# A change to a kernel

A Trainium2 kernel in raw Bass. Each change is traced through the code before it is run; then its result is given, and at the end why.

## The inputs

From the reference program:

~~~python
kernel_name = 'mk_gnn_resnorm_d1_gnn_r8_5acdc9'
~~~

The reference program's inputs, by name, type and shape:

~~~text
x: float32 [12500, 256]
src: int32 [200000]
dst: int32 [200000]
L0_gnn_Wk: float32 [256, 256]
L0_gnn_bk: float32 [256]
L0_gnn_Wq: float32 [256, 256]
L0_gnn_bq: float32 [256]
L0_gnn_Wv: float32 [256, 256]
L0_gnn_bv: float32 [256]
L0_gnn_Wa: float32 [256, 256]
L0_gnn_ba: float32 [256]
L0_gnn_rel_att: float32 [8, 32, 32]
L0_gnn_rel_msg: float32 [8, 32, 32]
L0_gnn_rel_pri: float32 [8]
L0_gnn_skip: float32 []
~~~

## The kernel

This version passes the check below. Parts that the changes do not touch are left out, as marked.

~~~python
from contextlib import ExitStack
import math
import concourse.bass as bass
from concourse import mybir
ALU = mybir.AluOpType
ACT = mybir.ActivationFunctionType
AX = mybir.AxisListType
F32 = mybir.dt.float32
BF16 = mybir.dt.bfloat16
I32 = mybir.dt.int32
P = 128
G = 15
C = P * G
R3 = 3
BIG = 1e30
EPS = 1e-5
PAIRS = [(g, min(2, G - g)) for g in range(0, G, 2)]
NQ = len(PAIRS)
FOURS = [(g, min(4, G - g)) for g in range(0, G, 4)]
NT = len(FOURS)
PRE = 5
class Tile2:
    def __init__(self, turn, off):
        self.turn, self.off, self.par = turn, off, off % 2
    def done(self, per=1, credit=0, back=0):
        return self.turn * (2 * per) + ((self.off + 1) * per + credit - back)
    def landed(self, per=16):
        return self.turn * per + (self.off // 2 + 1) * per
    def next(self):
        return Tile2(self.turn, self.off + 1)
class Chunk:
    def __init__(self, turn, off):
        self.turn, self.off, self.slot = turn, off, off % R3
    def at(self, per=1, j=None):
        return self.turn * (R3 * per) + ((self.off + PRE) * per + (per if j is None else j))
    def landed(self, per=16, ahead=0):
        return self.turn * per + (self.off // R3 + 1 + ahead) * per
    def number(self):
        return self.turn * R3 + self.off
    def plus(self, k):
        return Chunk(self.turn, self.off + k)
def gnn_program(nc, x, src, dst, Wk, bk, Wq, bq, Wv, bv, Wa, ba, rel_att, rel_msg, rel_pri, skip, out):
    N, D = x.shape
    E = src.shape[0]
    H, DK, _ = rel_att.shape
# ... lines 46 to 52 left out
    SM = R3 * ((W + JX + 2) // R3)
# ... lines 54 to 58 left out
    EP = 2 + E + TAIL
    NPAIR = -(-N // (2 * P))
    PL = NPAIR // 2
    assert NPAIR == 2 * PL + 1
    KC = 3 * G + 2
    with ExitStack() as ctx:
        def sb(name, shape, dt=F32):
            return ctx.enter_context(nc.sbuf_tensor(name, shape, dt))
# ... lines 67 to 70 left out
        res_dram = nc.dram_tensor("res_rows", (N + P, D), F32, kind="Internal").ap()
# ... lines 72 to 75 left out
        bank = [ctx.enter_context(nc.psum_tensor(f"bank{i}", [P, 512], F32)) for i in range(8)]
        ps_q = bank[0:3]
        ps_agg = bank[3]
        ps_oh = bank[4:6]
        ps_small = bank[6]
        ps_wf = bank[7]
        TAILT = ps_small[0:H, 0:P]
# ... lines 83 to 89 stand in the diff
        SLOT = G * KP
        def on_kv(slot, first, shape, dt=F32):
            steps, run = [], 1
            for n in reversed(shape[1:]):
                steps.insert(0, [run, n])
                run *= n
            if dt == BF16:
                whole = bass.AP(kv, slot * SLOT + first, [[R3 * SLOT, shape[0]], [1, run // 2]]).bitcast(BF16)
                return whole.rearrange("p (a b c) -> p a b c", a=shape[1], b=shape[2])
            ap = bass.AP(kv, slot * SLOT + first, [[R3 * SLOT, shape[0]]] + steps)
# ... lines 100 to 116 left out
        iota_w = on_kv(1, 6500, [P, P])
        padi = on_kv(2, 0, [16, 2 * (TAIL // 16)], I32)
        xt = on_kv(2, 2700, [P, 2, 2, D])
        xT = on_kv(2, 3724, [P, 2, 512])
        kvs = on_kv(2, 4748, [P, 2, 2, 2 * D])
        res = on_kv(2, 6796, [P, 2, 2, D]) if 6796 + 1024 <= SLOT else on_kv(1, 6700, [P, 2, 2, D])
# ... lines 123 to 129 stand in the diff
        bkv = sb("bkv", [P, 2 * D])
        wq = sb("wq", [P, 2, D])
        bq_w = sb("bq_w", [P, D])
        wa = sb("wa", [P, 2, D])
        ba_w = sb("ba_w", [P, D])
        skc = sb("skc", [P, 5])
        thr = sb("thr", [P, 4])
        ones = sb("ones", [P, P])
# ... lines 138 to 153 left out
        table_b = sb("table_b", [KC, G, P], BF16)
# ... lines 155 to 160 left out
        codes = sb("codes", [P, KC], BF16)
        codesT = sb("codesT", [KC, R3, P], BF16)
        onehot = sb("onehot", [P, G, P])
# ... lines 164 to 170 left out
        mlc = sb("mlc", [P, 2, H])
        mlT = sb("mlT", [H, R3, 2 * P])
# ... lines 173 to 198 left out
        consts = sem("consts")
# ... lines 200 to 202 left out
        dve_setup = sem("dve_setup")
        fold_in = sem("fold_in")
        fold_mm = sem("fold_mm")
        fold_cp = sem("fold_cp")
# ... lines 207 to 211 left out
        x_in = [sem("x_in0"), sem("x_in1")]
# ... lines 213 to 223 left out
        res_sum = sem("res_sum")
        res_out = [sem("res_out0"), sem("res_out1")]
# ... lines 226 to 232 left out
        def event(name, per=1, first=0):
            s = sem(name)
            prefill.append((s, (first + PRE) * per))
            return s
        u_rdy = event("u_rdy")
        sq_rdy = event("sq_rdy")
        hi_rdy = event("hi_rdy")
# ... lines 240 to 246 stand in the diff
        same_rdy = event("same_rdy")
        msk_rdy = event("msk_rdy")
        run_rdy = event("run_rdy")
        one_rdy = event("one_rdy")
        mlc_rdy = event("mlc_rdy")
        mlT_cp = event("mlT_cp")
        q_edge = event("q_edge", NQ)
        q_used = event("q_used", NQ)
        tail_rdy = event("tail_rdy")
        tail_T = event("tail_T")
        across_rdy = event("across_rdy")
        carry_T = event("carry_T")
        d_rdy = event("d_rdy")
        ex_rdy = event("ex_rdy")
        w_rdy = event("w_rdy", NT)
        agg_done = event("agg_done", NT, -1)
        acc_rdy = event("acc_rdy", 1, -1)
        carry_out = event("carry_out", 16, 0)
        carry_in = event("carry_in", 32, 0)
        tn_rdy = event("tn_rdy", 1, -1)
        tn_T = event("tn_T", 1, -1)
# ... lines 268 to 274 stand in the diff
        def bc(ap, axis, n):
            shape = list(ap.shape)
            return ap.unsqueeze(axis).to_broadcast(shape[:axis] + [n] + shape[axis:])
        def flat(t):
            return t.rearrange("p h g -> p (h g)")
        def back(t, width, first, n, rows=None):
            return bass.AP(t, first, [[width, rows or t.shape[0]], [-1, n]])
        def turns(eng):
# ... lines 283 to 289 stand in the diff
        def rows1(t, base):
            return bass.AP(t.tensor, base, [[t.shape[1], P], [1, t.shape[1]]])
        STEP = 2 * P * D
        block = ctx.enter_context(nc.Block())
        @block.sync
        def _(sp):
# ... lines 296 to 309 left out
            sp.dma_start(skc[:, 0:1], bass.AP(skip.tensor, 0, [[0, P], [1, 1]])).then_inc(wts_in, 16)
# ... lines 311 to 325 left out
            sp.dma_start(rows1(res_dram, N * D), zero_rows).then_inc(zeros_in, 16)
            for k in range(2):
                sp.dma_start(bass.AP(q_dram.tensor, N * QW + k * (QW // 2), [[QW, P], [1, QW // 2]]),
                             zero_rows[:, 0:QW // 4].bitcast(BF16)).then_inc(zeros_in, 16)
            def load_tile(t, base):
                sp.wait_ge(x_T, t.done())
                sp.nop(nofuse=True)
# ... lines 333 to 355 stand in the diff
            for k in range(2):
                sp.wait_ge(q_out[k], 16 * (PL + 2 - k))
                sp.wait_ge(res_out[k], 16 * (PL + 2 - k))
            def load_chunk(c, s):
                first = sp.value_load(base_i[0:1, bass.ds(s, 1)], min_val=0, max_val=EP - C - 2)
                second = sp.snap(first + 1)
                rows = sp.value_load(query_i[0:1, bass.ds(s + 2, 1)], min_val=0, max_val=N * QW)
                sp.wait_ge(q_used, c.plus(-R3).at(NQ))
                sp.nop(nofuse=True)
                sp.dma_start(dst_l[:, c.slot], bass.AP(dst_pad.tensor, first, [[G, P], [1, G + 2]]))\
# ... lines 366 to 368 left out
                sp.wait_ge(q_edge, c.plus(-R3).at(NQ))
                sp.nop(nofuse=True)
                sp.dma_start(qs[:, c.slot].rearrange("p k d -> p (k d)"), rows1(q_dram, rows)).then_inc(q_in[c.slot], 16)
            def load_residual(c, s):
                rows = sp.value_load(res_i[0:1, bass.ds(s + 2, 1)], min_val=0, max_val=N * D)
                sp.wait_ge(yy_rdy, c.plus(-R3).at())
                sp.nop(nofuse=True)
                sp.dma_start(xr[:, c.slot], rows1(res_dram, rows)).then_inc(xr_in[c.slot], 16)
            def carry_sums(c, s):
                row = sp.value_load(row_i[0:1, bass.ds(s + 1, 1)], min_val=0, max_val=(P - 1) * WC)
                more = sp.snap(row + D)
                sp.wait_ge(acc_rdy, c.plus(-1).at())
# ... lines 381 to 409 left out
            sp.wait_ge(out_done, Chunk(n, -1).at(32))
            sp.nop(nofuse=True)
            sp.dma_start(out[N - P:N], last_dram[P:2 * P]).then_inc(last_out, 16)
            sp.wait_ge(idx_in[2], Chunk(n, 2).landed(32))
            sp.nop(nofuse=True)
            sp.wait_ge(q_in[2], Chunk(n, 2).landed())
# ... lines 416 to 418 left out
        def _(pool):
# ... lines 420 to 424 left out
            pool.memset(knots[:, 0:1], N).then_inc(pool_knots, 1)
            pool.memset(knots[:, 1:3], N - 1).then_inc(pool_knots, 1)
# ... lines 427 to 430 left out
            pool.memset(ones[:, :], 1.0).then_inc(consts, 1)
            after(pool.memset(ident[:, :], 0.0))
            pool.affine_select(out=ident[:, :], in_=ident[:, :], compare_op=ALU.not_equal, fill=1.0,
                               base=0, pattern=[[-1, P]], channel_multiplier=1).then_inc(consts, 1)
            pool.iota(thr[:, 0:1], pattern=[[0, 1]], base=0, channel_multiplier=P,
                      allow_small_or_imprecise_dtypes=True).then_inc(consts, 1)
            pool.iota(thr[:, 1:2], pattern=[[0, 1]], base=0, channel_multiplier=1,
                      allow_small_or_imprecise_dtypes=True).then_inc(consts, 1)
# ... lines 439 to 446 stand in the diff
            pool.iota(nu[:, :], pattern=[[-1, P]], base=P, channel_multiplier=0,
                      allow_small_or_imprecise_dtypes=True).then_inc(consts, 1)
            pool.iota(pickr[:, 0:1], pattern=[[0, 1]], base=0, channel_multiplier=1,
                      allow_small_or_imprecise_dtypes=True).then_inc(consts, 1)
            after(pool.memset(lower, 1.0))
            pool.affine_select(out=lower, in_=lower, compare_op=ALU.is_gt, fill=0.0,
                               base=0, pattern=[[1, P]], channel_multiplier=-1).then_inc(consts, 1)
            pool.memset(codes[:, :], 1.0).then_inc(consts, 1)
            for k in range(2):
                pool.wait_ge(kv_out[k], 16 * (PL + 2 - k))
                pool.wait_ge(q_out[k], 16 * (PL + 2 - k))
                pool.wait_ge(res_out[k], 16 * (PL + 2 - k))
# ... lines 459 to 461 left out
            def gather(c):
                pool.wait_ge(idx_in[c.slot], c.landed(32))
                pool.nop(nofuse=True)
                for t, (g0, gn) in enumerate(FOURS):
                    pool.wait_ge(agg_done, c.plus(-R3).at(NT, t + 1))
# ... lines 467 to 481 left out
        def _(pe):
# ... lines 483 to 487 left out
            for k in range(3):
                last = nc.tensor.matmul(bank[1 + k][:, 0:SM], cmp[:, k * P:(k + 1) * P], act_a, start=True, stop=True)
# ... lines 490 to 493 left out
            for k in range(4):
                for a in range(2):
# ... lines 496 to 500 left out
                    last = nc.tensor.matmul(bank[2 * k + 1][:, a * P:(a + 1) * P], bwide[:, k, a], r,
                                            start=True, stop=True)
                last.then_inc(fold_mm, 1)
            def transpose_x(t):
                pe.wait_ge(x_in[t.par], t.landed())
                pe.wait_ge(x_Tc, t.done())
                for j in range(2):
                    for kh in range(2):
                        last = nc.tensor.transpose(bank[t.par][:, (2 * j + kh) * P:(2 * j + kh + 1) * P],
                                                   xt[:, t.par, j, kh * P:(kh + 1) * P], ident[:, :])
                last.then_inc(x_T, 1)
            def project(t):
                pe.wait_ge(x_Tc, t.done(credit=2))
                pe.wait_ge(kv_add, t.done())
                pe.wait_ge(q_add, t.done())
                for j in range(2):
                    for kh in range(2):
                        last = nc.tensor.matmul(bank[2 + 2 * t.par + j][:, :],
                                                xT[:, t.par, (2 * j + kh) * P:(2 * j + kh + 1) * P],
                                                wkv[:, kh], start=(kh == 0), stop=(kh == 1))
                    for kh in range(2):
                        last = nc.tensor.matmul(bank[6 + t.par][:, j * D:(j + 1) * D],
                                                xT[:, t.par, (2 * j + kh) * P:(2 * j + kh + 1) * P],
                                                wq[:, kh], start=(kh == 0), stop=(kh == 1))
                last.then_inc(kv_mm, 1)
            pe.wait_ge(fold_cp, 4)
            transpose_x(Tile2(0, 0))
            with pe.Fori(0, PL) as i:
                for b in range(2):
                    transpose_x(Tile2(i, b).next())
                    project(Tile2(i, b))
            project(Tile2(PL, 0))
# ... lines 533 to 555 stand in the diff
                                            codesT[:, k.slot], start=True, stop=True)
                last.then_inc(ohT_mm, 1)
            def spread_q(k, q):
                g0, gn = PAIRS[q]
                if q == 0:
                    pe.wait_ge(q_in[k.slot], k.landed())
                if q % 2 == 0:
                    pe.wait_ge(ohT_cp, k.at(NT, q // 2 + 1))
                pe.wait_ge(q_used, k.at(NQ, q - 2))
                for g in range(g0, g0 + gn):
                    for part in range(3):
                        last = nc.tensor.matmul(ps_q[(k.slot * NQ + q) % 3][:, (g - g0) * D:(g - g0 + 1) * D],
                                                onehotT[:, k.slot, g], qs[:, k.slot, part],
                                                start=(part == 0), stop=(part == 2))
                last.then_inc(q_edge, 1)
            def tails_T(c):
                pe.wait_ge(tail_rdy, c.at())
                nc.tensor.transpose(TAILT, bmax[:, :, G - 1], ident[:, :])
                nc.tensor.transpose(HEADT, bmax[:, :, 0], ident[:, :]).then_inc(tail_T, 1)
            def carries_T(c):
                pe.wait_ge(across_rdy, c.at())
                pe.nop(nofuse=True)
                nc.tensor.transpose(CARRY[:, 0:H], xs[:, 0:P], ident[0:H, 0:H])
                nc.tensor.transpose(FIRST, xs[:, P:P + 1], ident[0:H, 0:H])
                nc.tensor.transpose(CARRY[:, H:2 * H], ys[:, 1:P + 1], ident[0:H, 0:H]).then_inc(carry_T, 1)
            def aggregate(c, t):
                g0, gn = FOURS[t]
                if t == 0:
                    pe.wait_ge(acc_rdy, c.plus(-1).at())
                pe.wait_ge(oh_cp, c.at(NT, t + 1))
                pe.wait_ge(w_rdy, c.at(NT, t + 1))
                for g in range(g0, g0 + gn):
# ... lines 588 to 595 stand in the diff
                    last = nc.tensor.transpose(WFA[:, kh * P:(kh + 1) * P], tn[:, kh * P:(kh + 1) * P], ident[:, :])
                last.then_inc(tn_T, 1)
            def finish_mm(p):
                pe.wait_ge(tT_cp, p.at())
                pe.wait_ge(yy_rdy, p.plus(-1).at())
                nc.tensor.matmul(WFB, tT[:, 0:P], wa[:, 0], start=True, stop=False)
                nc.tensor.matmul(WFB, tT[:, P:2 * P], wa[:, 1], start=False, stop=True).then_inc(y_mm, 1)
# ... lines 603 to 610 stand in the diff
                spread_q(Chunk(0, 1), q)
            n = turns(pe)
            with pe.Fori(0, n) as i:
                for b in range(R3):
                    c = Chunk(i, b)
# ... lines 616 to 641 stand in the diff
            act.wait_ge(wts_in, N_WTS)
            nc.scalar.activation(skc[:, 1:2], skc[:, 0:1], ACT.Exp, scale=-1.0).then_inc(skip_exp, 1)
            def copy_xT(t):
                act.wait_ge(x_T, t.done(credit=2))
                act.wait_ge(kv_mm, t.done())
                nc.scalar.activation(xT[:, t.par], bank[t.par][:, :], ACT.Copy).then_inc(x_Tc, 1)
            def store_tile(t, base):
                act.wait_ge(kv_add, t.done(credit=2))
                act.dma_start(rows2(kv_dram, base), kvs[:, t.par]).then_inc(kv_out[t.par], 16)
            def query_part(t, part):
                if part == 0:
                    act.wait_ge(q_add, t.done(credit=2))
                    act.wait_ge(q_out[t.par], t.landed())
                    nc.scalar.activation(qb[:, t.par, :, 0:D], qf[:, t.par], ACT.Copy).then_inc(q_hi, 1)
                else:
                    act.wait_ge(q_rest, t.done(credit=2))
                    nc.scalar.activation(qb[:, t.par, :, D:2 * D], qrest[:, t.par], ACT.Copy).then_inc(q_mid, 1)
# ... lines 659 to 678 stand in the diff
            store_q(t, (N - 2 * P) * QW)
            count = [0]
            K_ACT, STEPS0 = 0, 0
            def lapped(ins):
                count[0] += 1
                ins.then_inc(astep, 1)
# ... lines 685 to 687 left out
            def edge_codes(k, at):
                got = lapped(nc.scalar.activation(nbw[:, :], nbw_t[:, bass.ds(k.number(), 1)], ACT.Copy))
                act.wait_ge(idx_in[k.slot], k.landed(32))
                act.wait_ge(lo_rdy, k.plus(-1).at())
                settle(at, got)
                nc.scalar.activation(u[:, k.slot], dst_l[:, k.slot], ACT.Relu, scale=-1.0, bias=nbw[:, 0:1])\
                    .then_inc(u_rdy, 1)
                act.wait_ge(code_T, k.plus(-1).at())
                act.wait_ge(u_rdy, k.at())
                nc.scalar.activation(codes[:, 0:G], u[:, k.slot, 1:G + 1], ACT.Copy)
            def square_high(k):
                act.wait_ge(sq_rdy, k.at())
                nc.scalar.activation(codes[:, G:2 * G], sq[:, :], ACT.Copy).then_inc(hi_rdy, 1)
            def masks(k, at):
                act.wait_ge(same_rdy, k.at())
                nc.scalar.activation(msk[:, :], same[:, :], ACT.Copy, scale=BIG, bias=-BIG).then_inc(msk_rdy, 1)
                act.wait_ge(tail_rdy, k.plus(-R3).at())
                act.wait_ge(msk_rdy, k.at())
                inner = runs[:, k.slot, 0:H * G].rearrange("p (h g) -> p h g", h=H)[:, :, 1:G]
                nc.scalar.activation(inner, bc(msk[:, 1:G], 1, H), ACT.Copy)
                nc.scalar.activation(link[:, :], msk[:, 0:G + 1:G], ACT.Copy, bias=-BIG).then_inc(run_rdy, 1)
            def link_masks(k):
                act.wait_ge(one_rdy, k.at())
                nc.scalar.activation(mlc[:, :, :], bc(msk[:, 0:G + 1:G], 2, H), ACT.Identity, bias=one_run[:, 0:1])\
# ... lines 712 to 731 stand in the diff
                act.wait_ge(ohT_mm, k.at(NT, t + 1))
                if t == 0:
                    act.wait_ge(q_edge, k.plus(-R3).at(NQ))
                nc.scalar.activation(onehotT[:, k.slot, g0:g0 + gn].rearrange("p g k -> p (g k)"),
                                     ps[:, 0:gn * P], ACT.Relu).then_inc(ohT_cp, 1)
            def copy_sums(p):
                act.wait_ge(agg_done, p.at(NT))
                act.wait_ge(carry_out, p.at(16))
                act.wait_ge(tn_rdy, p.plus(-1).at())
                nc.scalar.activation(acc[:, :], ps_agg[:, 0:WC], ACT.Copy).then_inc(acc_rdy, 1)
            def weights(c):
                act.wait_ge(d_rdy, c.at())
                nc.scalar.activation(kv[:, c.slot, :, 2 * D:2 * D + H], dexp[:, :, :], ACT.Exp).then_inc(ex_rdy, 1)
            def copy_tT(p):
                act.wait_ge(tn_T, p.at())
                act.wait_ge(y_mm, p.plus(-1).at())
                nc.scalar.activation(tT[:, :], WFA, ACT.Copy).then_inc(tT_cp, 1)
            def statistics(p, at):
                cols = ln[:, p.slot]
                act.wait_ge(yy_rdy, p.at())
                act.wait_ge(fin_done, p.plus(-R3).at())
                mean = lapped(nc.scalar.activation(scratch[:, :], yy[:, p.slot], ACT.Copy, scale=-1.0 / (16 * D),
                                                   accum_out=cols[:, 0:1]))
                settle(at, mean)
                var = lapped(nc.scalar.activation(scratch[:, :], yy[:, p.slot], ACT.Square, scale=1.0 / 16,
                                                  bias=cols[:, 0:1], accum_out=cols[:, 4:5]))
                settle(at, var)
                half = lapped(nc.scalar.activation(cols[:, 1:2], cols[:, 4:5], ACT.Identity, scale=0.5,
                                                   bias=lnc[:, 0:1]))
                settle(at, half)
                nc.scalar.activation(cols[:, 2:3], cols[:, 1:2].bitcast(I32), ACT.Exp, scale=-math.log(2.0) / (1 << 24),
                                     bias=lnc[:, 1:2]).then_inc(var_rdy, 1)
            def layer_norm(p):
                act.wait_ge(norm_rdy, p.at())
                nc.scalar.activation(yy[:, p.slot], yy[:, p.slot], ACT.Identity, scale=ln[:, p.slot, 7:8],
                                     bias=ln[:, p.slot, 3:4]).then_inc(fin_done, 1)
            assert D == 256
            act.wait_ge(setup_done, 1)
            c0 = Chunk(0, 0)
            for b in range(2):
                k = Chunk(0, b)
# ... lines 773 to 780 stand in the diff
            K_ACT = 4 * R3
            n = turns(act)
            with act.Fori(0, n) as i:
                count[0] = 0
# ... lines 785 to 816 stand in the diff
            def after(ins):
                step[0] += 1
                ins.then_inc(dve_setup, 1)
                v.wait_ge(dve_setup, step[0])
            v.wait_ge(consts, N_CONST)
# ... lines 822 to 825 left out
            after(v.tensor_tensor(tcol[:, 0:1], tcol[:, 0:1], tcol[:, 8:9], ALU.mult))
# ... lines 827 to 830 left out
            v.scalar_tensor_tensor(out=tcol[:, 4:5], in0=tcol[:, 3:4], scalar=1.0, in1=tcol[:, 2:3], op0=ALU.add,
                                   op1=ALU.mult).then_inc(tab_in, 1)
# ... lines 833 to 909 left out
            for a in range(2):
                last = v.tensor_scalar(rfold[:, 2, a], ident[:, :], pcol[:, a:a + 1], 1.0 / math.sqrt(DK),
# ... lines 912 to 914 left out
            last.then_inc(fold_in, 1)
# ... lines 916 to 919 left out
            for k, (wt, off, bt) in enumerate(((wkv, 0, bkv), (wkv, D, bkv), (wq, 0, bq_w), (wa, 0, ba_w))):
                v.wait_ge(fold_mm, k + 1)
                folded = bank[2 * k][:, :].rearrange("p (a c) -> p a c", a=2)
                bias = bank[2 * k + 1][:, 0:D]
                if k == 1:
# ... lines 925 to 927 left out
                    last = v.tensor_copy(bt[:, off:off + D].rearrange("p (d h) -> p d h", h=H),
                                         bias.rearrange("p (h d) -> p d h", h=H))
                elif k == 0:
                    after(v.tensor_copy(wt[:, :, off:off + D], folded))
                    last = v.tensor_copy(bt[:, off:off + D], bias)
                elif k == 2:
                    after(v.tensor_copy(wt[:, :, :], folded))
                    last = v.tensor_copy(bt[:, :], bias)
                else:
                    after(v.tensor_scalar(wt[:, :, :], folded, skc[:, 3:4], None, ALU.mult))
# ... lines 938 to 943 stand in the diff
                                bc(bq_w[:, :], 1, 2), ALU.add).then_inc(q_add, 1)
                v.wait_ge(kv_out[t.par], t.landed())
                for j in range(2):
                    last = v.tensor_tensor(kvs[:, t.par, j], bank[2 + 2 * t.par + j][:, :], bkv[:, :], ALU.add)
                last.then_inc(kv_add, 1)
# ... lines 949 to 958 stand in the diff
            with v.Fori(0, PL) as i:
                for b in range(2):
                    add_bias(Tile2(i, b))
            add_bias(Tile2(PL, 0))
            count = [0]
            mark = {}
            K_DVE, STEPS0 = 0, 0
            def lapped(ins):
# ... lines 967 to 971 left out
            def squares(k):
                v.wait_ge(u_rdy, k.at())
                v.tensor_tensor(sq[:, :], u[:, k.slot, 1:G + 1], u[:, k.slot, 1:G + 1], ALU.mult).then_inc(sq_rdy, 1)
            def sames(k):
                v.tensor_tensor(same[:, :], u[:, k.slot, 1:G + 2], u[:, k.slot, 0:G + 1], ALU.is_equal).then_inc(same_rdy, 1)
            def heads_a(k):
                mark["eq"] = lapped(v.tensor_tensor(headm[:, k.slot], bc(u[:, k.slot, 1:G + 1], 1, 2),
                                                    bc(u[:, k.slot, 1:G + 1:G - 1], 2, G), ALU.is_equal))
            def square_low(k):
                v.wait_ge(hi_rdy, k.at())
                v.tensor_tensor(codes[:, 2 * G:3 * G], sq[:, :], codes[:, G:2 * G], ALU.subtract).then_inc(lo_rdy, 1)
            def heads_b(k, at):
                v.wait_ge(run_rdy, k.at())
                settle(at, mark["eq"])
                lapped(v.scalar_tensor_tensor(out=headm[:, k.slot], in0=headm[:, k.slot], scalar=BIG,
                                              in1=bc(link[:, :], 2, G), op0=ALU.mult, op1=ALU.add))
            def one_runs(k):
                v.tensor_reduce(one_run[:, :], msk[:, 1:G], AX.X, ALU.min).then_inc(one_rdy, 1)
            def multiply(k, q):
                g0, gn = PAIRS[q]
                v.wait_ge(gat[k.slot][q], k.landed(16 * gn))
                v.wait_ge(q_edge, k.at(NQ, q + 1))
                v.tensor_tensor(prod[:, q // 2 % 2, g0 % 4:g0 % 4 + gn], kv[:, k.slot, g0:g0 + gn, 0:D],
                                ps_q[(k.slot * NQ + q) % 3][:, 0:gn * D].rearrange("p (g d) -> p g d", d=D),
                                ALU.mult).then_inc(q_used, 1)
            def scores(k, t):
                g0, gn = FOURS[t]
                v.wait_ge(q_used, k.at(NQ, min(2 * t + 2, NQ)))
                mark["scores"] = lapped(v.tensor_reduce(score[:, k.slot, :, g0:g0 + gn].rearrange("p h g -> p g h"),
                                                        prod[:, t % 2, 0:gn].rearrange("p g (h d) -> p g h d", d=DK),
                                                        AX.X, ALU.add))
                if t == 0:
                    mark["scores0"] = mark["scores"]
# ... lines 1005 to 1015 left out
            def across(c, at):
                b = c.slot
                v.wait_ge(mlT_cp, c.at())
                v.wait_ge(tail_T, c.at())
                lapped(v.tensor_tensor_scan(xs[:, 1:P + 1], mlT[:, b, 0:P], TAILT, -BIG, ALU.add, ALU.max))
                v.tensor_tensor_scan(back(ys, P + 1, P - 1, P, H), back(mlT, R3 * 2 * P, (2 * b + 2) * P - 1, P),
                                     back(ps_small, 512, 2 * P - 1, P, H), -BIG, ALU.add, ALU.max)\
                    .then_inc(across_rdy, 1)
            def carried(c):
                v.wait_ge(carry_T, c.at())
                mark["tu"] = lapped(v.tensor_tensor(tu[:, :, :, :],
                                                    bc(CARRY.rearrange("p (k h) -> p k h", k=2), 3, G),
                                                    bc(headm[:, c.slot], 2, H), ALU.add))
            def either(at):
                settle(at, mark["tu"])
                mark["either"] = lapped(v.tensor_tensor(tu[:, 1], tu[:, 0], tu[:, 1], ALU.max))
            def top(c, at):
                settle(at, mark["either"])
                v.wait_ge(tail_rdy, c.at())
                mark["top"] = lapped(v.tensor_tensor(tu[:, 1], tu[:, 1], bmax[:, :, :], ALU.max))
            def distance(c, at):
                settle(at, mark["top"])
                v.tensor_tensor(dexp[:, :, :], score[:, c.slot].rearrange("p h g -> p g h"),
                                tu[:, 1].rearrange("p h g -> p g h"), ALU.subtract).then_inc(d_rdy, 1)
            def first_max(c):
                settle(c, mark["scores0"])
                v.wait_ge(carry_T, c.at())
                lapped(v.tensor_copy(score[0:1, c.plus(1).slot, :, 0], FIRST))
# ... lines 1044 to 1054 left out
            def weigh(c, t):
                g0, gn = FOURS[t]
                if t == 0:
                    v.wait_ge(ex_rdy, c.at())
                    v.wait_ge(carry_in, c.at(32))
                vals = kv[:, c.slot, g0:g0 + gn, D:2 * D].rearrange("p g (d h) -> p g d h", h=H)
                ins = v.tensor_tensor(vals, vals, bc(kv[:, c.slot, g0:g0 + gn, 2 * D:2 * D + H], 2, DK), ALU.mult)
                if t == 0:
                    mark["weigh"] = lapped(ins)
                else:
                    ins.then_inc(w_rdy, 1)
            def first_weight(c, at):
                settle(at, mark["weigh"])
                first = kv[0:1, c.slot, 0, 2 * D:2 * D + H]
                v.tensor_tensor(first, first, z_first[0:1, :], ALU.mult).then_inc(w_rdy, 1)
# ... lines 1070 to 1093 left out
            v.memset(ps_agg[:, :], 0.0).then_inc(agg_done, NT)
# ... lines 1095 to 1113 left out
            with v.Fori(0, n) as i:
                count[0] = 0
                for b in range(R3):
                    c = Chunk(i, b)
                    p, n1, n2 = c.plus(-1), c.plus(1), c.plus(2)
                    old = c.plus(-2)
                    settle(c, count[0])
                    forward(c)
# ... lines 1122 to 1162 stand in the diff
            count[0] = 0
            settle(end, 0)
            for k in range(5):
                rstd_step(Chunk(n, -2), end, k)
            norm_a(p)
            norm_b(end)
            norm_c(p, end)
# ... lines 1170 to 1188 left out
~~~

## The check

Each version is built for the chip and then run in the instruction-level simulator with its race detector on. The run must end, and the outputs must be finite and agree with the reference within bounds. A version can fail by a data race, a semaphore race, a deadlock, NaN or inf, wrong values, a read of memory that it has not written, or a refusal by the build. The simulator fills memory that was never written with NaN and refuses most reads of bytes that still belong to an earlier tile.

## Change 1, to the kernel above

~~~diff
--- before.py
+++ after.py
@@ -83,7 +83,8 @@
         HEADT = ps_small[0:H, P:2 * P]
         CARRY = ps_small[:, 2 * P:2 * P + 2 * H]
         FIRST = ps_small[0:1, 2 * P + 2 * H:2 * P + 3 * H]
-        CODET = ps_oh[0][:, 2 * P:2 * P + P // 2].bitcast(BF16)[0:KC, :]
+        CODET = ps_wf[:, D:D + P // 2].bitcast(BF16)[0:KC, :]
+        MASKT = ps_wf[0:H, 0:2 * P]
         WFA = ps_wf[:, 0:D]
         WFB = ps_wf[:, D:2 * D]
         kv = sb("kv", [P, R3, G, KP])
@@ -123,7 +124,6 @@
         assert 2 * (TAIL // 16) <= 2700 and 6796 <= SLOT and SM <= 300 and 6700 + 1024 <= SLOT
         ident = sb("ident", [P, P])
         ident_b = sb("ident_b", [P, P], BF16)
-        nu_p = sb("nu_p", [P, P])
         bcol = sb("bcol", [P, 4, 2])
         pcol = sb("pcol", [P, 2])
         wkv = sb("wkv", [P, 2, 2 * D])
@@ -240,7 +240,8 @@
         lo_rdy = event("lo_rdy")
         code_T = event("code_T")
         code_cp = event("code_cp")
-        oh_abs = event("oh_abs", NT)
+        oh_mm = event("oh_mm", NT)
+        mask_T = event("mask_T")
         oh_cp = event("oh_cp", NT)
         ohT_mm = event("ohT_mm", NT)
         ohT_cp = event("ohT_cp", NT)
@@ -268,7 +269,7 @@
         tT_cp = event("tT_cp", 1, -1)
         y_mm = event("y_mm", 1, -1)
         yy_rdy = event("yy_rdy", 1, -1)
-        var_rdy = event("var_rdy", 1, -1)
+        var_rdy = event("var_rdy", 1, -2)
         norm_rdy = event("norm_rdy", 1, -2)
         fin_done = event("fin_done", 1, -2)
         out_done = event("out_done", 32, -2)
@@ -283,7 +284,7 @@
             eng.wait_ge(tables, 1)
             return eng.value_load(cnt_i[0:1, 0:1], min_val=1, max_val=SM // R3 - 1)
         N_WTS = 16 * (4 + 4 + HPB + 1 + 2 * HPB)
-        N_CONST = 12
+        N_CONST = 11
         def rows2(t, base):
             d = t.shape[1]
             return bass.AP(t.tensor, base, [[d, P], [P * d, 2], [1, d]])
@@ -333,23 +334,13 @@
                 sp.wait_ge(res_sum, t.done())
                 sp.nop(nofuse=True)
                 sp.dma_start(xt[:, t.par], rows2(x, base)).then_inc(x_in[t.par], 16)
-            def store_res(t, base):
-                sp.wait_ge(res_sum, t.done(credit=2))
-                sp.nop(nofuse=True)
-                sp.dma_start(rows2(res_dram, base), res[:, t.par]).then_inc(res_out[t.par], 16)
             load_tile(Tile2(0, 0), 0)
             load_tile(Tile2(0, 1), STEP)
             with sp.Fori(0, PL - 1) as i:
                 for b in range(2):
-                    x_here = sp.snap(i * (2 * STEP) + b * STEP)
                     x_next = sp.snap(i * (2 * STEP) + (b + 2) * STEP)
                     load_tile(Tile2(i, b + 2), x_next)
-                    store_res(Tile2(i, b), x_here)
             load_tile(Tile2(PL, 0), (N - 2 * P) * D)
-            for b in range(2):
-                store_res(Tile2(PL - 1, b), (2 * PL - 2 + b) * STEP)
-            sp.wait_ge(res_out[1], 16 * (PL + 1))
-            store_res(Tile2(PL, 0), (N - 2 * P) * D)
             n = turns(sp)
             sp.wait_ge(pads_in, 96)
             sp.wait_ge(zeros_in, 48)
@@ -439,8 +430,6 @@
             pool.iota(iota_s, pattern=[[1, SM]], base=0, channel_multiplier=0,
                       allow_small_or_imprecise_dtypes=True).then_inc(consts, 1)
             pool.iota(iota_w, pattern=[[P, P]], base=P, channel_multiplier=0,
-                      allow_small_or_imprecise_dtypes=True).then_inc(consts, 1)
-            pool.iota(nu_p[:, :], pattern=[[-1, P]], base=P, channel_multiplier=0,
                       allow_small_or_imprecise_dtypes=True).then_inc(consts, 1)
             pool.iota(grid[:, :], pattern=[[-1, G]], base=0, channel_multiplier=1,
                       allow_small_or_imprecise_dtypes=True).then_inc(consts, 1)
@@ -533,23 +522,35 @@
             pe.wait_ge(kv_add, 2 * PL + 3)
             pe.wait_ge(q_add, 2 * PL + 3)
             def codes_T(k):
-                pe.wait_ge(ohT_cp, k.plus(-1).at(NT, NT - 1))
+                pe.wait_ge(yy_rdy, k.plus(-4).at())
                 pe.wait_ge(lo_rdy, k.at())
                 pe.nop(nofuse=True)
-                nc.tensor.transpose(CODET, codes[:, :], ident_b[:, :])
+                nc.tensor.transpose(CODET, codes[:, :], ident_b[:, :]).then_inc(code_T, 1)
+            def masks_T(k):
+                pe.wait_ge(code_cp, k.at())
                 pe.wait_ge(mlc_rdy, k.at())
                 pe.nop(nofuse=True)
                 for m in range(2):
-                    last = nc.tensor.transpose(ps_oh[0][0:H, m * P:(m + 1) * P], mlc[:, m], ident[:, :])
-                last.then_inc(code_T, 1)
-            def onehotT_unit(k, t):
+                    last = nc.tensor.transpose(MASKT[:, m * P:(m + 1) * P], mlc[:, m], ident[:, :])
+                last.then_inc(mask_T, 1)
+            def onehot_unit(c, t):
+                g0, gn = FOURS[t]
+                if t < 2:
+                    pe.wait_ge(ohT_cp, c.plus(1).at(NT, NT - 1 + t))
+                else:
+                    pe.wait_ge(oh_cp, c.at(NT, t - 1))
+                nc.tensor.matmul(ps_oh[t % 2][:, 0:gn * P], codesT[:, c.slot],
+                                 table_b[:, g0:g0 + gn].rearrange("k g n -> k (g n)"), start=True, stop=True)\
+                    .then_inc(oh_mm, 1)
+            def onehotT_unit(k, t, first=False):
                 g0, gn = FOURS[t]
                 pe.wait_ge(code_cp, k.at())
-                pe.wait_ge(mlT_cp, k.at())
                 if t >= 2:
                     pe.wait_ge(ohT_cp, k.at(NT, t - 1))
+                elif first:
+                    pe.wait_ge(ohT_cp, k.plus(-1).at(NT, NT - 1 + t))
                 else:
-                    pe.wait_ge(ohT_cp, k.plus(-1).at(NT, NT - 1 + t))
+                    pe.wait_ge(oh_cp, k.plus(-2).at(NT, NT - 1 + t))
                 ps = ps_oh[t % 2]
                 for g in range(g0, g0 + gn):
                     last = nc.tensor.matmul(ps[:, (g - g0) * P:(g - g0 + 1) * P], table_b[:, g],
@@ -588,8 +589,9 @@
                     last = nc.tensor.matmul(ps_agg[:, 0:WC], onehot[:, g], kv[:, c.slot, g, D:D + WC],
                                             start=(g == 0), stop=(g == G - 1))
                 last.then_inc(agg_done, 1)
-            def finish_T(p):
+            def finish_T(p, lead):
                 pe.wait_ge(tn_rdy, p.at())
+                pe.wait_ge(mlT_cp, p.plus(lead).at())
                 pe.wait_ge(tT_cp, p.plus(-1).at())
                 pe.wait_ge(yy_rdy, p.plus(-1).at())
                 for kh in range(2):
@@ -603,8 +605,9 @@
             for b in range(2):
                 k = Chunk(0, b)
                 codes_T(k)
+                masks_T(k)
                 for t in range(NT):
-                    onehotT_unit(k, t)
+                    onehotT_unit(k, t, first=True)
             for q in range(NQ):
                 spread_q(Chunk(0, 0), q)
             for q in range(3):
@@ -616,26 +619,31 @@
                     p, n1, n2 = c.plus(-1), c.plus(1), c.plus(2)
                     tails_T(c)
                     spread_q(n1, 3)
+                    onehot_unit(c, 0)
                     spread_q(n1, 4)
+                    onehot_unit(c, 1)
                     carries_T(c)
+                    spread_q(n1, 5)
+                    onehot_unit(c, 2)
                     codes_T(n2)
-                    spread_q(n1, 5)
-                    finish_T(p)
+                    onehot_unit(c, 3)
                     spread_q(n1, 6)
+                    masks_T(n2)
                     onehotT_unit(n2, 0)
+                    aggregate(c, 0)
+                    finish_T(p, 3)
+                    onehotT_unit(n2, 1)
+                    spread_q(n1, 7)
+                    aggregate(c, 1)
                     finish_mm(p)
-                    spread_q(n1, 7)
-                    onehotT_unit(n2, 1)
-                    aggregate(c, 0)
                     onehotT_unit(n2, 2)
-                    aggregate(c, 1)
                     onehotT_unit(n2, 3)
                     spread_q(n2, 0)
                     aggregate(c, 2)
                     spread_q(n2, 1)
+                    spread_q(n2, 2)
                     aggregate(c, 3)
-                    spread_q(n2, 2)
-            finish_T(Chunk(n, -1))
+            finish_T(Chunk(n, -1), 2)
             finish_mm(Chunk(n, -1))
         @block.scalar
         def _(act):
@@ -659,20 +667,27 @@
             def store_q(t, base):
                 act.wait_ge(q_low, t.done(credit=2))
                 act.dma_start(rows2(q_dram, base), qb[:, t.par]).then_inc(q_out[t.par], 16)
+            def store_res(t, base):
+                act.wait_ge(res_sum, t.done(credit=2))
+                act.dma_start(rows2(res_dram, base), res[:, t.par]).then_inc(res_out[t.par], 16)
             copy_xT(Tile2(0, 0))
             with act.Fori(0, PL) as i:
                 for b in range(2):
                     t = Tile2(i, b)
                     kv_here = act.snap(i * (4 * STEP) + b * 2 * STEP)
                     q_here = act.snap(i * (4 * P * QW) + b * 2 * P * QW)
+                    x_here = act.snap(i * (2 * STEP) + b * STEP)
                     copy_xT(t.next())
+                    store_res(t, x_here)
                     query_part(t, 0)
                     store_tile(t, kv_here)
                     query_part(t, 1)
                     store_q(t, q_here)
             act.wait_ge(kv_out[1], 16 * (PL + 1))
             act.wait_ge(q_out[1], 16 * (PL + 1))
+            act.wait_ge(res_out[1], 16 * (PL + 1))
             t = Tile2(PL, 0)
+            store_res(t, (N - 2 * P) * D)
             query_part(t, 0)
             store_tile(t, (N - 2 * P) * 2 * D)
             query_part(t, 1)
@@ -712,20 +727,18 @@
                     .then_inc(mlc_rdy, 1)
             def copy_codes(k):
                 act.wait_ge(code_T, k.at())
-                act.wait_ge(ohT_mm, k.plus(-R3).at(NT))
+                act.wait_ge(oh_mm, k.plus(-R3).at(NT))
                 nc.scalar.activation(codesT[:, k.slot], CODET, ACT.Copy).then_inc(code_cp, 1)
+            def copy_masks(k):
+                act.wait_ge(mask_T, k.at())
                 act.wait_ge(across_rdy, k.plus(-R3).at())
-                nc.scalar.activation(mlT[:, k.slot], ps_oh[0][0:H, 0:2 * P], ACT.Copy).then_inc(mlT_cp, 1)
-            def onehot_rows(c, t):
+                nc.scalar.activation(mlT[:, k.slot], MASKT, ACT.Copy).then_inc(mlT_cp, 1)
+            def copy_onehot(c, t):
                 g0, gn = FOURS[t]
+                act.wait_ge(oh_mm, c.at(NT, t + 1))
                 act.wait_ge(agg_done, c.plus(-1).at(NT, t + 1))
-                for g in range(g0, g0 + gn):
-                    last = nc.scalar.activation(onehot[:, g], nu_p[:, :], ACT.Abs, scale=-1.0,
-                                                bias=u[:, c.slot, g + 1:g + 2])
-                last.then_inc(oh_abs, 1)
-                act.wait_ge(oh_abs, c.at(NT, t + 1))
-                group = onehot[:, g0:g0 + gn].rearrange("p g k -> p (g k)")
-                nc.scalar.activation(group, group, ACT.Relu, scale=-1.0, bias=ones[:, 0:1]).then_inc(oh_cp, 1)
+                nc.scalar.activation(onehot[:, g0:g0 + gn].rearrange("p g k -> p (g k)"),
+                                     ps_oh[t % 2][:, 0:gn * P], ACT.Relu).then_inc(oh_cp, 1)
             def copy_onehotT(k, t):
                 g0, gn = FOURS[t]
                 ps = ps_oh[t % 2]
@@ -773,8 +786,9 @@
                 edge_codes(k, c0)
                 square_high(k)
                 masks(k, c0)
+                copy_codes(k)
                 link_masks(k)
-                copy_codes(k)
+                copy_masks(k)
                 for t in range(NT):
                     copy_onehotT(k, t)
             STEPS0 = count[0]
@@ -785,32 +799,34 @@
                 for b in range(R3):
                     c = Chunk(i, b)
                     p, n1, n2 = c.plus(-1), c.plus(1), c.plus(2)
+                    edge_codes(n2, c)
                     copy_sums(p)
-                    edge_codes(n2, c)
-                    onehot_rows(c, 0)
+                    copy_onehot(c, 0)
+                    statistics(c.plus(-2), c)
+                    copy_onehot(c, 1)
                     square_high(n2)
                     masks(n2, c)
+                    copy_onehot(c, 2)
+                    weights(c)
+                    copy_codes(n2)
+                    copy_onehot(c, 3)
+                    link_masks(n2)
+                    copy_masks(n2)
+                    copy_onehotT(n2, 0)
                     layer_norm(c.plus(-2))
-                    link_masks(n2)
-                    copy_codes(n2)
-                    onehot_rows(c, 1)
-                    weights(c)
                     copy_tT(p)
-                    copy_onehotT(n2, 0)
-                    onehot_rows(c, 2)
                     copy_onehotT(n2, 1)
-                    statistics(p, c)
-                    onehot_rows(c, 3)
                     copy_onehotT(n2, 2)
                     copy_onehotT(n2, 3)
                 assert count[0] == K_ACT, count
             p, end = Chunk(n, -1), Chunk(n, 0)
             count[0] = 0
             copy_sums(p)
-            layer_norm(Chunk(n, -2))
-            copy_tT(p)
-            statistics(p, end)
-            layer_norm(p)
+            for old in (Chunk(n, -2), p):
+                if old.off == -1:
+                    copy_tT(p)
+                statistics(old, end)
+                layer_norm(old)
         @block.vector
         def _(v):
             step = [0]
@@ -938,6 +954,10 @@
                     last = v.tensor_scalar(bt[:, :], bias, skc[:, 3:4], None, ALU.mult)
                 last.then_inc(fold_cp, 1)
             def add_bias(t):
+                v.wait_ge(x_in[t.par], t.landed())
+                v.wait_ge(res_out[t.par], t.landed())
+                v.scalar_tensor_tensor(out=res[:, t.par], in0=xt[:, t.par], scalar=skc[:, 4:5], in1=bc(ba_w[:, :], 1, 2),
+                                       op0=ALU.mult, op1=ALU.add).then_inc(res_sum, 1)
                 v.wait_ge(kv_mm, t.done(credit=2))
                 v.wait_ge(q_low, t.done())
                 v.tensor_tensor(qf[:, t.par], bank[6 + t.par][:, :].rearrange("p (j d) -> p j d", j=2),
@@ -949,10 +969,6 @@
                 v.wait_ge(q_hi, t.done(credit=2))
                 v.wait_ge(q_mid, t.done())
                 v.tensor_tensor(qrest[:, t.par], qf[:, t.par], qb[:, t.par, :, 0:D], ALU.subtract).then_inc(q_rest, 1)
-                v.wait_ge(x_in[t.par], t.landed())
-                v.wait_ge(res_out[t.par], t.landed())
-                v.scalar_tensor_tensor(out=res[:, t.par], in0=xt[:, t.par], scalar=skc[:, 4:5], in1=bc(ba_w[:, :], 1, 2),
-                                       op0=ALU.mult, op1=ALU.add).then_inc(res_sum, 1)
                 v.wait_ge(q_mid, t.done(credit=2))
                 v.tensor_tensor(qb[:, t.par, :, 2 * D:3 * D], qrest[:, t.par], qb[:, t.par, :, D:2 * D], ALU.subtract)\
                     .then_inc(q_low, 1)
@@ -1122,41 +1138,41 @@
                     multiply(n1, 0)
                     backward(c, c)
                     multiply(n1, 1)
+                    squares(n2)
+                    sames(n2)
                     scores(n1, 0)
-                    squares(n2)
+                    across(c, c)
+                    heads_a(n2)
+                    square_low(n2)
+                    multiply(n1, 2)
+                    carried(c)
+                    heads_b(n2, c)
+                    either(c)
+                    first_max(c)
+                    top(c, c)
+                    one_runs(n2)
+                    distance(c, c)
+                    multiply(n1, 3)
+                    scores(n1, 1)
                     norm_a(p)
-                    sames(n2)
+                    weigh(c, 0)
                     norm_b(c)
-                    heads_a(n2)
+                    first_weight(c, c)
                     norm_c(p, c)
-                    across(c, c)
+                    weigh(c, 1)
+                    multiply(n1, 4)
                     rstd_step(old, c, 0)
-                    multiply(n1, 2)
+                    multiply(n1, 5)
                     rstd_step(old, c, 1)
-                    square_low(n2)
+                    scores(n1, 2)
                     rstd_step(old, c, 2)
-                    multiply(n1, 3)
+                    weigh(c, 2)
                     rstd_step(old, c, 3)
-                    carried(c)
+                    multiply(n1, 6)
                     rstd_step(old, c, 4)
-                    first_max(c)
-                    either(c)
-                    scores(n1, 1)
-                    top(c, c)
-                    heads_b(n2, c)
-                    distance(c, c)
-                    one_runs(n2)
-                    multiply(n1, 4)
-                    multiply(n1, 5)
-                    scores(n1, 2)
-                    weigh(c, 0)
+                    multiply(n1, 7)
                     residual(p)
-                    first_weight(c, c)
-                    weigh(c, 1)
-                    multiply(n1, 6)
-                    multiply(n1, 7)
                     scores(n1, 3)
-                    weigh(c, 2)
                     weigh(c, 3)
                 assert count[0] == K_DVE, count
             p, end = Chunk(n, -1), Chunk(n, 0)
~~~

### Trace

1. The diff, in order.
 - CODET moves from `ps_oh[0]` (bank 4) to `ps_wf` columns 256..319 (bank 7). MASKT is new on bank 7, columns 0..255.
 - `nu_p` and its iota go; N_CONST goes from 12 to 11.
 - `oh_abs` goes; `oh_mm` and `mask_T` are new; `var_rdy` prefill drops from 4 to 3.
 - `store_res` moves from the SP queue to the ACT queue.
 - PE: `codes_T` is split, `onehot_unit` is new, the waits of `onehotT_unit` and `finish_T` change, and the loop is reordered.
 - ACT: `onehot_rows` becomes `copy_onehot`; `copy_codes` is split; `statistics` moves to `c.plus(-2)`; the tail changes.
 - DVE: the `res` instruction moves to the head of `add_bias`; the chunk loop is reordered.

2. Bank 7 over a middle chunk c. `codes_T(c+2)` waits `yy_rdy, k.plus(-4)`, that is chunk c-2, whose WFB read is then over. `masks_T` waits `code_cp`, so CODET has been read. `finish_T(p, 3)` waits `mlT_cp` of p+3 = c+2, so MASKT has been read. `finish_mm` waits `tT_cp`. Each change of user of the bank is ordered. In the prologue, `codes_T` of chunk 0 needs yy_rdy (-4+5)+1 = 2 against a prefill of 4; chunk 1 needs 3. Before `codes_T(Chunk(0,1))`, `onehotT_unit(0, 2)` has waited for a copy that ACT queues behind `copy_masks(0)`. Closed.

3. Banks 4 and 5. `onehot_unit(c,0)` waits ohT_cp of c+1 at count 3 (unit 2, bank 4), and t=1 waits count 4 (unit 3, bank 5). t=2 and t=3 wait oh_cp 1 and 2. `onehotT_unit(n2,0)` waits oh_cp(c) 3, and t=1 waits 4. With `first=True`, chunk 0 needs (-1+5)*4+3 = 19 and then 20, against a prefill of 20. Closed by those counts.

4. Is the matmul one-hot the same matrix as before? lhsT is `codesT` [47,128] and rhs is `table_b` [47, up to 512], so the output is [edge, g*128+n], the transpose of the existing onehotT product, and 512 fp32 fill one bank. ReLU follows in both. The removed `nu_p` had the same iota as `nu`. The slot of `codesT` is rewritten by `copy_codes(c+2)` after `oh_mm` of c-1 at 4. Closed.

5. Buffers that lost a wait. `code_T` no longer covers the reads of `mlc`, but ACT waits `mask_T` in `copy_masks(n1)` before it reaches `link_masks(n2)`. `u` slot c-1 is rewritten after `lo_rdy` of c+1, which DVE issues after its reads of the older slot; ACT no longer reads `u` in `onehot_rows`. Closed.

6. Deadlock over one chunk. ACT `copy_onehot(c,0)` needs PE after `spread_q(n1,3)`, which needs multiply(n1,0), early on DVE. DVE `square_low` needs `square_high`, behind copies 0 and 1, which need spreads 3 and 4. `heads_b` needs `masks`, before copy 2. `distance` precedes multiply 3, which frees `spread_q(n1,6)` and so `masks_T`. `first_weight` needs `weights`, behind copy 2. `copy_tT` sits behind `layer_norm`, which needs `rstd_step` 4; that needs spread 6, already issued. `residual(p)` needs `finish_mm`, which needs multiply 4 through spread 7. No cycle appears.

7. Statistics. For c=0, `statistics` of chunk -2 raises var_rdy from 3 to 4, and the wait for -2 is 4. It reads `yy` slot 1, which `layer_norm(c.plus(-2))` already read in the passing version; the initialising lines are left out. ACT steps per chunk stay 1+3 = 4 = K_ACT/3. In the tail, n-2 is handled before `copy_tT(p)` and n-1 after it, matching DVE's order. `finish_T(Chunk(n,-1), 2)` needs mlT_cp of Chunk(n,1), the last one copied. Closed.

8. `store_res` on ACT. `res_sum` with credit 2 names its own tile. The last tile overlaps only its predecessor in DRAM, and `act.wait_ge(res_out[1], 16 * (PL + 1))` stands before it. `load_tile` needs `res_sum` of tile t-2, now raised earlier. Closed.

9. The moved `res` instruction and its new neighbours on DVE. Before, the first DVE instruction of `add_bias` was preceded by `v.wait_ge(kv_mm, t.done(credit=2))`. `project` runs on PE after `pe.wait_ge(fold_cp, 4)`, so that wait also proved that the fourth fold copy was complete. Now the first instruction is
 `v.scalar_tensor_tensor(out=res[:, t.par], in0=xt[:, t.par], scalar=skc[:, 4:5], in1=bc(ba_w[:, :], 1, 2), ...)`
 behind only `x_in` and `res_out`. Who writes `ba_w`? The fold entry k=3 is `(wa, 0, ba_w)`: its last instruction is `last = v.tensor_scalar(bt[:, :], bias, skc[:, 3:4], None, ALU.mult)` with `last.then_inc(fold_cp, 1)`. No DVE wait on fold_cp follows. After the two definitions the next thing is `v.Fori(0, PL)` and the first trip of `add_bias(Tile2(0, 0))`.

10. Can the two remaining waits order that write? `res_out[0]` for tile 0 is 16, met by its prefill. `x_in[0]` for tile 0 is 16, raised by the DMA of `load_tile(Tile2(0, 0), 0)`, which waits `x_T` and `res_sum` at 1, against initial credit; nothing printed there follows `fold_cp`. Some SP lines before it are left out, but the printed chain carries no edge from the `ba_w` write. So `ba_w` [128,256] is written by one DVE instruction and read by the next datapath instruction on the same engine, with no semaphore between.

11. Is program order enough? The Trainium skill's VectorE page says no: the drain between operations does not make a same-engine read-after-write safe, and stale tails were measured with no semaphore between two consecutive operations. The kernel itself treats such pairs with `after(...)` and `settle(...)`, for example `after(v.tensor_copy(wt[:, :, :], folded))`. On later trips the `kv_mm` wait of trip 0 has already ordered `ba_w`, so only the first trip is exposed, and it occurs on every run.

12. Weighing. The bank 7 sharing, the bank 4/5 alternation, the shifted statistics and the queue orders are closed by printed waits. The read of `ba_w` in the first `add_bias` has lost the `kv_mm`, `fold_cp` chain that ordered it. The race detector is expected to report that unordered write and read in SBUF before the chunk loop starts.

Verdict before the run: it fails with a data race (chance of passing: 12 in 100).

### Result

The version failed with a data race.

~~~text
RaceCondition: Single-core race (core 0)
READ(ba_w) without proper synchronization with prior op WRITE(ba_w) which is DVE instruction #150, but this READ is only synchronized with DVE instructions through #149.
Prior Instruction I-2766 : DVE TensorScalarPtr wait:S[dve_setup]>=84 out=[dt.float32@ba_w_set:[[256, 128], [1, 256]]] in=[dt.float32@bank7_set:[[512, 128], [1, 256]], dt.float32@skc_set+3:[[5, 128], [1, 1]]] op0=AluOpType.mult reverse0=False op1=AluOpType.bypass reverse1=False apply_transpose=False is_tensor_scalar_addr=False is_scalar_tensor_tensor=False is_tensor_tensor_scan=False negate_second_output=False  update:S[fold_cp]++1
Current Instruction I-2778 : DVE TensorScalarPtr wait:S[res_out0]>=R[DVE_tmp_2774] out=[dt.float32@kv_set+14500:[[23400, 128], [1, 512]]] in=[dt.float32@kv_set+18300:[[23400, 128], [1, 512]], dt.float32@skc_set+4:[[5, 128], [1, 1]], dt.float32@ba_w_set:[[256, 128], [0, 2], [1, 256]]] op0=AluOpType.mult reverse0=False op1=AluOpType.add reverse1=False apply_transpose=False is_tensor_scalar_addr=False is_scalar_tensor_tensor=True is_tensor_tensor_scan=False negate_second_output=False  update:S[res_sum]++1
~~~

## Trying a fix

Steps 9 to 11 found this fault. The unordered WRITE(ba_w) is DVE instruction #150, I-2766, the fourth raiser of `fold_cp`. The reader I-2778 waits on `res_out0` and knows only #149. The repair must wait on DVE for `fold_cp` at 4, once, before the tile loop.

~~~diff
--- before.py
+++ after.py
@@ -973,4 +973,5 @@
                 v.tensor_tensor(qb[:, t.par, :, 2 * D:3 * D], qrest[:, t.par], qb[:, t.par, :, D:2 * D], ALU.subtract)\
                     .then_inc(q_low, 1)
+            v.wait_ge(fold_cp, 4)
             with v.Fori(0, PL) as i:
                 for b in range(2):
~~~

Each of the four fold entries raises `fold_cp` by one on its last instruction, so count 4 needs the `ba_w` write complete. All four stand earlier in the DVE queue and need nothing from the tile loop, so the wait cannot deadlock. The early `res` instruction stays early within `add_bias`. The remaining risk is a second fault in the reordered chunk loop, which this race hid; its printed waits on banks 4, 5 and 7 look closed. Chance of passing: 83 in 100.

The patched version passed the check.

The run confirms that one wait outside the loop restores the edge and that the simulator then reports no second fault; no chip ran the patched version. The patch cures the fault and adds only the order that the first `res` instruction needs. The change's reordering inside `add_bias` stays whole. `bkv` and `bq_w` need no mending: their reads still stand behind `kv_mm`. The try's "must" is too strong: to put the `res` instruction back behind the `kv_mm` wait would order the read too, but it would take back that part of the change.

## Why change 1 failed

The rule that decides the case is stated by the Trainium skill's VectorE page: program order and the drain do not make a same-engine read-after-write safe. Before the change, `v.wait_ge(kv_mm, t.done(credit=2))` protected the read, because PE reaches `project` only after `pe.wait_ge(fold_cp, 4)`.

That page measured stale values for a tail read and for a per-partition scalar. This full-width read, which starts at column 0, is neither form, so whether a chip would return stale bytes here is not settled (not run).

The trace in hindsight. The forecast was right, and steps 9 to 11 decided it.

One slip is in step 9, "After the two definitions the next thing is `v.Fori(0, PL)`": one definition, `add_bias`, stands between the fold loop and `v.Fori`. A second is the example in step 11: after `after(v.tensor_copy(wt[:, :, :], folded))` the next DVE instruction, `last = v.tensor_copy(bt[:, :], bias)`, does not read `wt`, so it is no read-after-write pair; `settle(at, mark["tu"])` in `either` guards a true one. The finding is unaffected by either slip.

Left-out lines carry part of the argument. Step 10's "met by its prefill" and the initial credit in steps 8 and 10 rest on them, as does step 10's account of the SP lines. So do step 7's match with the DVE tail and what steps 2 and 6 take from `residual` and `rstd_step`, whose bodies are not printed. The patched version passed the check, which bears out the conclusions of steps 2 to 8 for the simulator only.

To carry over. When an instruction is moved ahead of a wait on its own engine, list every earlier access that the wait ordered, directly or through another engine. Check each operand of the moved instruction for another wait that orders it: the inputs against earlier writes, constants set up before the loop included, and the output against earlier reads and writes.
